# A change to a kernel

A Trainium2 kernel in raw Bass. Each change is traced through the code before it is run; then its result is given, and at the end why.

## The inputs

From the reference program:

~~~python
kernel_name = 'mk_rec_standalone_d1_rec_r8_82b683'
~~~

The reference program's inputs, by name, type and shape:

~~~text
r_x_num: float32 [512, 13]
r_x_cat: int32 [512, 26]
L0_rec_bias: float32 [1]
L0_rec_w_num: float32 [13, 1]
L0_rec_lin_cat: float32 [26, 12500, 1]
L0_rec_v_num: float32 [13, 64]
L0_rec_v_cat: float32 [26, 12500, 64]
L0_rec_W1: float32 [1677, 1024]
L0_rec_b1: float32 [1024]
L0_rec_W2: float32 [1024, 512]
L0_rec_b2: float32 [512]
L0_rec_W3: float32 [512, 256]
L0_rec_b3: float32 [256]
L0_rec_Wo: float32 [256, 1]
L0_rec_bo: float32 [1]
~~~

## The kernel

This version passes the check below.

~~~python
from contextlib import ExitStack
import concourse.bass as bass
from concourse import mybir
P = 128
F32 = mybir.dt.float32
F32R = mybir.dt.float32r
BF16 = mybir.dt.bfloat16
I32 = mybir.dt.int32
ALU = mybir.AluOpType
ACT = mybir.ActivationFunctionType
AX = mybir.AxisListType
NUM = 13
FIELDS, VOCAB, K = 26, 12500, 64
ROW = K + 1
BATCH = 512
TILES = BATCH // P
LAST = TILES - 1
H1, H2, H3 = 1024, 512, 256
CHUNKS = FIELDS * K // P
GROUPS = (CHUNKS + 1) // 2
HALF = 512
QUARTER = 256
STACK = 32
NV = K + 2
NW0, NV0, NX0 = 0, H1, H1 + NV
NSEL0 = NX0 + BATCH
NCOLS = NSEL0 + P
NROWS = 16
W1_ITEMS, W2_ITEMS, W3_ITEMS = CHUNKS, (H1 // P) * H2 // H1, (H2 // P) * H3 // H1
ITEMS = W1_ITEMS + W2_ITEMS + W3_ITEMS
RING = 4
SLOTS = 4
def chunks_of(j):
    return 2 * j, min(2 * j + 2, CHUNKS)
def deepfm_kernel(nc, x_cat, table, numeric, row_consts, weights, out):
    with ExitStack() as ctx:
        def sb(name, shape, dt=F32):
            return ctx.enter_context(nc.sbuf_tensor(name, shape, dt))
        def ps(name, shape):
            return ctx.enter_context(nc.psum_tensor(name, shape, F32))
        def sem(name):
            return ctx.enter_context(nc.semaphore(name))
        cat = sb("cat", [P, TILES, FIELDS], I32)
        wrap = sb("wrap", [P, TILES * FIELDS])
        field_base = sb("field_base", [P, TILES, FIELDS], I32)
        rows = sb("rows", [P, TILES, FIELDS], I32)
        g = sb("g", [P, CHUNKS, 2 * ROW])
        ident = sb("ident", [P, P])
        ident_r = sb("ident_r", [P, P], F32R)
        raw = sb("raw", [P, RING, H1])
        w_hi = sb("w_hi", [P, ITEMS, H1], F32R)
        w_lo = sb("w_lo", [P, ITEMS, H1], F32R)
        num_r = sb("num_r", [P, NCOLS], F32R)
        consts = sb("consts", [P, H3 + 2])
        v_sq = sb("v_sq", [STACK, 1])
        x_hi = sb("x_hi", [P, SLOTS, P], F32R)
        x_lo = sb("x_lo", [P, SLOTS, P], F32R)
        h1t_hi = sb("h1t_hi", [P, H1 // P, P], F32R)
        h1t_lo = sb("h1t_lo", [P, H1 // P, P], F32R)
        h2t_hi = sb("h2t_hi", [P, H2 // P, P], F32R)
        h2t_lo = sb("h2t_lo", [P, H2 // P, P], F32R)
        junk_sq = sb("junk_sq", [P, 2 * P], BF16)
        junk_h3 = sb("junk_h3", [P, H3], BF16)
        junk_fm = sb("junk_fm", [P, K], BF16)
        field_sum = sb("field_sum", [P, 2, GROUPS, ROW])
        sq_sum = sb("sq_sum", [P, 2, GROUPS])
        num_terms = sb("num_terms", [P, TILES, NV + 2])
        lin_const = sb("lin_const", [P, 1])
        num_sq_half = sb("num_sq_half", [P, TILES])
        s_vec = sb("s_vec", [P, ROW])
        s_all = sb("s_all", [P, ROW])
        fm_a = sb("fm_a", [P, 1])
        fm_b = sb("fm_b", [P, 1])
        fm_c = sb("fm_c", [P, 1])
        fm = sb("fm", [P, TILES])
        deep = sb("deep", [P, TILES])
        hidden = sb("hidden", [P, NCOLS])
        h1 = hidden[:, 0:H1]
        h2 = hidden[:, H1:H1 + H2]
        x_sq = hidden[0:STACK, NX0:NX0 + BATCH]
        out_row = raw[0:1, 0, 0:BATCH]
        acc1 = [ps(f"acc1_{i}", [P, HALF]) for i in range(2)]
        xt_ps = [ps(f"xt_ps{i}", [P, HALF]) for i in range(2)]
        ht_ps = [ps(f"ht_ps{i}", [P, HALF]) for i in range(2)]
        acc2 = ps("acc2", [P, HALF])
        acc3 = ps("acc3", [P, HALF])
        twin_ps = [ht_ps[0], ht_ps[1], acc2]
        quarter_ps = [ht_ps[0], ht_ps[1], xt_ps[1], acc1[0]]
        cat_in = [sem(f"cat_in{i}") for i in range(2)]
        num_in = sem("num_in")
        consts_in = sem("consts_in")
        raw_in = [sem(f"raw_in{s}") for s in range(RING)]
        rows_in = [sem(f"rows_in{c}") for c in range(CHUNKS)]
        base_made = sem("base_made")
        zeros_made = sem("zeros_made")
        num_zeroed = sem("num_zeroed")
        ident_made = sem("ident_made")
        ident_r_made = sem("ident_r_made")
        index_step = sem("index_step")
        rows_ready = sem("rows_ready")
        hi_made = sem("hi_made")
        twin_made = sem("twin_made")
        lo_made = sem("lo_made")
        num_hi_made = sem("num_hi_made")
        num_lo_made = sem("num_lo_made")
        squares_made = sem("squares_made")
        num_ps = sem("num_ps")
        num_step = sem("num_step")
        xt_done = sem("xt_done")
        xhi_done = sem("xhi_done")
        xlo_done = sem("xlo_done")
        l1_done = sem("l1_done")
        l1_half0 = sem("l1_half0")
        squared = sem("squared")
        summed = sem("summed")
        relu1a = sem("relu1a")
        relu1b = sem("relu1b")
        h1t_done = sem("h1t_done")
        h1hi_done = sem("h1hi_done")
        h1lo_done = sem("h1lo_done")
        l2_done = sem("l2_done")
        relu2 = sem("relu2")
        relu2b = sem("relu2b")
        h2t_done = sem("h2t_done")
        h2hi_done = sem("h2hi_done")
        h2lo_done = sem("h2lo_done")
        l3_done = sem("l3_done")
        fm_step = sem("fm_step")
        fm_done = sem("fm_done")
        acc3_free = sem("acc3_free")
        deep_done = sem("deep_done")
        row_turned = sem("row_turned")
        result_done = sem("result_done")
        stored = sem("stored")
        block = ctx.enter_context(nc.Block())
        def quarter(q):
            return slice(q * QUARTER, (q + 1) * QUARTER)
        def xt(n):
            return xt_ps[n % 2][:, 0:P]
        def xt_rows(n):
            return xt_ps[n % 2][0:1, P:2 * P]
        def embeddings(j):
            c0, c1 = chunks_of(j)
            return g[:, c0:c1, 1:1 + 2 * K]
        def linear(j):
            c0, c1 = chunks_of(j)
            return g[:, c0:c1, 0:2 * ROW:2 * ROW - 1]
        def chunk_landed(eng, t, c):
            eng.wait_ge(rows_in[c], 32 * (t + 1))
        @block.sync
        def _(sp):
            by_tile = x_cat.rearrange("(t p) f -> p t f", p=P)
            def weight(i):
                if i >= RING:
                    sp.wait_ge(lo_made, 2 * (i - RING + 1))
                sp.dma_start(raw[:, i % RING, :], weights[i]).then_inc(raw_in[i % RING], 16)
            def numeric_stacks(k0, k1):
                for k in range(k0, k1):
                    sp.dma_start(hidden[k * STACK:k * STACK + NROWS, :], numeric).then_inc(num_in, 16)
            sp.dma_start(cat[:, 0, :], x_cat[0:P, :]).then_inc(cat_in[0], 16)
            weight(0)
            weight(1)
            chunk_landed(sp, 0, 0)
            sp.dma_start(cat[:, 1:TILES, :], by_tile[:, 1:TILES, :]).then_inc(cat_in[1], 16)
            weight(2)
            chunk_landed(sp, 0, 1)
            weight(3)
            chunk_landed(sp, 0, 2)
            weight(4)
            weight(5)
            sp.wait_ge(num_zeroed, 1)
            numeric_stacks(0, 2)
            weight(6)
            numeric_stacks(2, 4)
            weight(7)
            sp.dma_start(consts[:, :], row_consts).then_inc(consts_in, 16)
            for i in range(8, ITEMS):
                weight(i)
            flat = out.rearrange("b o -> o b")
            sp.wait_ge(result_done, LAST)
            sp.dma_start(flat[:, 0:LAST * P], out_row[:, 0:LAST * P]).then_inc(stored, 16)
            sp.wait_ge(result_done, TILES)
            sp.dma_start(flat[:, LAST * P:BATCH], out_row[:, LAST * P:BATCH]).then_inc(stored, 16)
            sp.wait_ge(stored, 32)
        @block.gpsimd
        def _(pool):
            pool.iota(field_base[:, :, :], [[0, TILES], [VOCAB, FIELDS]], base=0,
                      channel_multiplier=0).then_inc(base_made, 1)
            pool.memset(ident[:, :], 0.0).then_inc(zeros_made, 1)
            pool.wait_ge(zeros_made, 1)
            pool.affine_select(out=ident[:, :], in_=ident[:, :], compare_op=ALU.not_equal, fill=1.0,
                               base=0, pattern=[[-1, P]], channel_multiplier=1).then_inc(ident_made, 1)
            for t in range(TILES):
                if t < 2:
                    pool.wait_ge(rows_ready, t + 1)
                for c in range(CHUNKS):
                    if t > 0:
                        pool.wait_ge(xt_done, (t - 1) * CHUNKS + c + 1)
                        if c % 2 == 0:
                            pool.wait_ge(squared, (t - 1) * GROUPS + c // 2 + 1)
                            pool.wait_ge(summed, 2 * ((t - 1) * GROUPS + c // 2 + 1))
                    for a in range(2):
                        pool.indirect_dma_start(
                            g[:, c, a * ROW:(a + 1) * ROW], None, table,
                            bass.IndirectOffsetOnAxis(rows[:, t, 2 * c + a:2 * c + a + 1], 0))\
                            .then_inc(rows_in[c], 16)
        @block.scalar
        def _(act):
            def high_part(i):
                act.wait_ge(raw_in[i % RING], 16 * (i // RING + 1))
                act.activation(w_hi[:, i, :], raw[:, i % RING, :], ACT.Copy).then_inc(hi_made, 1)
            def x_high(t, c):
                n = t * CHUNKS + c
                if n >= SLOTS:
                    act.wait_ge(l1_done, n - SLOTS + 1)
                act.wait_ge(xt_done, n + 1)
                act.activation(x_hi[:, n % SLOTS, :], xt(n), ACT.Copy).then_inc(xhi_done, 1)
            def squares(t, j):
                c0, c1 = chunks_of(j)
                for c in range(c0, c1):
                    chunk_landed(act, t, c)
                if j == 0 and t >= 2:
                    act.wait_ge(fm_done, t - 1)
                if t * GROUPS + j > 0:
                    act.wait_ge(squared, t * GROUPS + j)
                act.activation(junk_sq[:, 0:(c1 - c0) * P], embeddings(j), ACT.Square,
                               accum_out=sq_sum[:, t % 2, j:j + 1]).then_inc(squared, 1)
            def numeric_high():
                act.wait_ge(num_in, 64)
                act.activation(num_r[:, :], hidden[:, :], ACT.Copy).then_inc(num_hi_made, 1)
                act.activation(junk_h3[0:STACK, 0:K], hidden[0:STACK, NV0:NV0 + K], ACT.Square,
                               accum_out=v_sq[:, :]).then_inc(squares_made, 1)
            def numeric_squares():
                act.wait_ge(num_lo_made, 3)
                act.activation(x_sq, x_sq, ACT.Square).then_inc(squares_made, 1)
            def hidden1_relu(t):
                act.wait_ge(l1_half0, t + 1)
                act.activation(h1[:, 0:HALF], acc1[0][:, :], ACT.Relu).then_inc(relu1a, 1)
            def hidden1_high(t, a):
                act.wait_ge(h1t_done, 2 * t + a + 1)
                act.activation(h1t_hi[:, 4 * a:4 * a + 4, :], ht_ps[a][:, :], ACT.Copy)\
                   .then_inc(h1hi_done, 1)
            def hidden2_relu(t):
                act.wait_ge(l2_done, t + 1)
                act.activation(h2, acc2[:, :], ACT.Relu).then_inc(relu2, 1)
            def hidden2_high(t):
                act.wait_ge(h2t_done, t + 1)
                act.activation(h2t_hi[:, :, :], ht_ps[0][:, :], ACT.Copy).then_inc(h2hi_done, 1)
            act.wait_ge(ident_made, 1)
            act.activation(ident_r[:, :], ident[:, :], ACT.Copy).then_inc(ident_r_made, 1)
            high_part(0)
            high_part(1)
            for c in range(CHUNKS):
                x_high(0, c)
                if c + 2 <= W1_ITEMS + 1:
                    high_part(c + 2)
                if c % 2 or c == CHUNKS - 1:
                    squares(0, c // 2)
                if c == 7:
                    numeric_high()
                if c == 9:
                    numeric_squares()
            hidden1_relu(0)
            x_high(1, 0)
            high_part(15)
            x_high(1, 1)
            squares(1, 0)
            high_part(16)
            x_high(1, 2)
            high_part(17)
            x_high(1, 3)
            squares(1, 1)
            x_high(1, 4)
            hidden1_high(0, 0)
            hidden1_high(0, 1)
            x_high(1, 5)
            squares(1, 2)
            x_high(1, 6)
            hidden2_relu(0)
            x_high(1, 7)
            squares(1, 3)
            hidden2_high(0)
            for c in range(8, CHUNKS):
                x_high(1, c)
                if c % 2 or c == CHUNKS - 1:
                    squares(1, c // 2)
            for t in range(2, TILES):
                hidden1_relu(t - 1)
                x_high(t, 0)
                hidden1_high(t - 1, 0)
                hidden1_high(t - 1, 1)
                x_high(t, 1)
                squares(t, 0)
                x_high(t, 2)
                hidden2_relu(t - 1)
                x_high(t, 3)
                squares(t, 1)
                hidden2_high(t - 1)
                for c in range(4, CHUNKS):
                    x_high(t, c)
                    if c % 2 or c == CHUNKS - 1:
                        squares(t, c // 2)
            act.wait_ge(l1_half0, TILES)
            for q in range(2):
                act.activation(h1[:, quarter(q)], acc1[0][:, quarter(q)], ACT.Relu).then_inc(relu1a, 1)
            for q in range(4):
                act.wait_ge(h1t_done, 2 * LAST + q + 1)
                act.activation(h1t_hi[:, 2 * q:2 * q + 2, :], quarter_ps[q][:, 0:QUARTER], ACT.Copy)\
                   .then_inc(h1hi_done, 1)
            act.wait_ge(l2_done, TILES)
            act.activation(hidden[:, H1:H1 + QUARTER], acc2[:, 0:QUARTER], ACT.Relu).then_inc(relu2, 1)
            for a in range(2):
                act.wait_ge(h2t_done, TILES + a)
                act.activation(h2t_hi[:, 2 * a:2 * a + 2, :], ht_ps[a][:, 0:2 * P], ACT.Copy)\
                   .then_inc(h2hi_done, 1)
        @block.vector
        def _(dve):
            flat = cat[:, :, :].rearrange("p t f -> p (t f)")
            all_rows = rows[:, :, :].rearrange("p t f -> p (t f)")
            base = field_base[:, :, :].rearrange("p t f -> p (t f)")
            def row_numbers(cols, step):
                dve.tensor_scalar(wrap[:, cols], flat[:, cols], 0.0, float(VOCAB), ALU.is_lt, ALU.mult)\
                   .then_inc(index_step, 1)
                dve.wait_ge(index_step, step + 1)
                dve.scalar_tensor_tensor(wrap[:, cols], flat[:, cols], -float(VOCAB), wrap[:, cols],
                                         ALU.max, ALU.add).then_inc(index_step, 1)
                dve.wait_ge(index_step, step + 2)
                dve.wait_ge(base_made, 1)
                dve.scalar_tensor_tensor(all_rows[:, cols], wrap[:, cols], float(VOCAB - 1), base[:, cols],
                                         ALU.min, ALU.add).then_inc(rows_ready, 1)
            def low_part(d):
                i, cols = d // 2, slice(d % 2 * HALF, (d % 2 + 1) * HALF)
                dve.wait_ge(twin_made, d + 1)
                dve.tensor_tensor(w_lo[:, i, cols], raw[:, i % RING, cols], twin_ps[d % 3][:, :],
                                  ALU.subtract).then_inc(lo_made, 1)
            def numeric_low(parts, cols):
                tile = num_r[parts, cols]
                dve.tensor_tensor(tile, hidden[parts, cols], tile.bitcast(F32), ALU.subtract)\
                   .then_inc(num_lo_made, 1)
            def numeric_terms():
                dve.wait_ge(num_ps, 1)
                terms = acc3[:, 0:TILES * (NV + 2)].rearrange("p (t v) -> p t v", t=TILES)
                dve.tensor_copy(num_terms[:, :, 0:NV + 1], terms[:, :, 0:NV + 1])\
                   .then_inc(acc3_free, 1)
                dve.wait_ge(consts_in, 16)
                dve.tensor_tensor(lin_const[:, :], consts[:, H3:H3 + 1], consts[:, H3 + 1:H3 + 2],
                                  ALU.add).then_inc(num_step, 1)
                dve.wait_ge(acc3_free, 1)
                dve.wait_ge(num_step, 1)
                dve.tensor_scalar(num_sq_half[:, :], num_terms[:, :, NV], -0.5, lin_const[:, :],
                                  ALU.mult, ALU.add).then_inc(num_step, 1)
                dve.wait_ge(num_step, 2)
                dve.tensor_tensor(num_terms[:, :, K], num_terms[:, :, K], num_sq_half[:, :],
                                  ALU.add).then_inc(num_step, 1)
            def x_low(t, c):
                n = t * CHUNKS + c
                dve.wait_ge(xhi_done, n + 1)
                dve.tensor_tensor(x_lo[:, n % SLOTS, :], xt(n), x_hi[:, n % SLOTS, :].bitcast(F32),
                                  ALU.subtract).then_inc(xlo_done, 1)
            def sums(t, j):
                for c in range(*chunks_of(j)):
                    chunk_landed(dve, t, c)
                dve.tensor_reduce(field_sum[:, t % 2, j, 0:K],
                                  embeddings(j).rearrange("p c (a k) -> p k c a", a=2),
                                  AX.XY, ALU.add).then_inc(summed, 1)
                dve.tensor_reduce(field_sum[:, t % 2, j, K:ROW], linear(j), AX.XY, ALU.add)\
                   .then_inc(summed, 1)
            def hidden1_relu(t):
                dve.wait_ge(l1_done, (t + 1) * CHUNKS)
                dve.tensor_scalar(h1[:, HALF:H1], acc1[1][:, :], 0.0, None, ALU.max).then_inc(relu1b, 1)
            def hidden1_low(t, a):
                dve.wait_ge(h1hi_done, 2 * t + a + 1)
                dve.tensor_tensor(h1t_lo[:, 4 * a:4 * a + 4, :],
                                  ht_ps[a][:, :].rearrange("p (c b) -> p c b", b=P),
                                  h1t_hi[:, 4 * a:4 * a + 4, :].bitcast(F32), ALU.subtract)\
                   .then_inc(h1lo_done, 1)
            def hidden2_low(t):
                dve.wait_ge(h2hi_done, t + 1)
                dve.tensor_tensor(h2t_lo[:, :, :], ht_ps[0][:, :].rearrange("p (c b) -> p c b", b=P),
                                  h2t_hi[:, :, :].bitcast(F32), ALU.subtract).then_inc(h2lo_done, 1)
            def interactions(t):
                dve.wait_ge(summed, 2 * (t + 1) * GROUPS)
                dve.tensor_reduce(s_vec[:, :], field_sum[:, t % 2, :, :].rearrange("p j k -> p k j"), AX.X,
                                  ALU.add).then_inc(fm_step, 1)
                dve.wait_ge(fm_step, 5 * t + 1)
                dve.tensor_tensor(s_all[:, :], s_vec[:, :], num_terms[:, t, 0:ROW], ALU.add)\
                   .then_inc(fm_step, 1)
                dve.wait_ge(squared, (t + 1) * GROUPS)
                dve.tensor_reduce(fm_b[:, :], sq_sum[:, t % 2, :], AX.X, ALU.add).then_inc(fm_step, 1)
                dve.wait_ge(fm_step, 5 * t + 3)
                dve.tensor_tensor_reduce(junk_fm[:, :], s_all[:, 0:K], s_all[:, 0:K], 0.5, 0.0,
                                         ALU.mult, ALU.add, fm_a[:, :]).then_inc(fm_step, 1)
                dve.scalar_tensor_tensor(fm_c[:, :], fm_b[:, :], -0.5, s_all[:, K:ROW],
                                         ALU.mult, ALU.add).then_inc(fm_step, 1)
                dve.wait_ge(fm_step, 5 * t + 5)
                dve.tensor_tensor(fm[:, t:t + 1], fm_c[:, :], fm_a[:, :], ALU.add).then_inc(fm_done, 1)
            def deep_sum(t):
                dve.wait_ge(l3_done, t + 1)
                dve.scalar_tensor_tensor(junk_h3[:, :], acc3[:, 0:H3], 0.0, consts[:, 0:H3],
                                         ALU.max, ALU.mult, accum_out=deep[:, t:t + 1])\
                   .then_inc(deep_done, 1)
            def result_row(t, n):
                dve.wait_ge(row_turned, t + 1)
                dve.tensor_copy(out_row[:, t * P:(t + 1) * P], xt_rows(n)).then_inc(result_done, 1)
            dve.wait_ge(cat_in[0], 16)
            row_numbers(slice(0, FIELDS), 0)
            dve.memset(hidden[:, :], 0.0).then_inc(num_zeroed, 1)
            low_part(0)
            low_part(1)
            for c in range(CHUNKS):
                x_low(0, c)
                if c == 2:
                    dve.wait_ge(cat_in[1], 16)
                    row_numbers(slice(FIELDS, TILES * FIELDS), 2)
                low_part(2 * c + 2)
                low_part(2 * c + 3)
                if c % 2 or c == CHUNKS - 1:
                    sums(0, c // 2)
                if c == 7:
                    dve.wait_ge(num_hi_made, 1)
                    numeric_low(slice(2 * STACK, P), slice(0, NX0))
                if c == 8:
                    numeric_low(slice(STACK, 2 * STACK), slice(NX0, NCOLS))
                    numeric_low(slice(2 * STACK, 3 * STACK), slice(NX0, NCOLS))
                if c == 11:
                    numeric_terms()
            hidden1_relu(0)
            x_low(1, 0)
            low_part(28)
            low_part(29)
            x_low(1, 1)
            low_part(30)
            low_part(31)
            x_low(1, 2)
            low_part(32)
            low_part(33)
            x_low(1, 3)
            low_part(34)
            low_part(35)
            sums(1, 0)
            sums(1, 1)
            x_low(1, 4)
            dve.wait_ge(num_step, 3)
            interactions(0)
            hidden1_low(0, 0)
            hidden1_low(0, 1)
            x_low(1, 5)
            sums(1, 2)
            x_low(1, 6)
            x_low(1, 7)
            sums(1, 3)
            hidden2_low(0)
            x_low(1, 8)
            x_low(1, 9)
            sums(1, 4)
            x_low(1, 10)
            deep_sum(0)
            x_low(1, 11)
            sums(1, 5)
            x_low(1, 12)
            sums(1, 6)
            result_row(0, CHUNKS + 11)
            for t in range(2, TILES):
                hidden1_relu(t - 1)
                x_low(t, 0)
                hidden1_low(t - 1, 0)
                hidden1_low(t - 1, 1)
                x_low(t, 1)
                interactions(t - 1)
                sums(t, 0)
                x_low(t, 2)
                x_low(t, 3)
                sums(t, 1)
                hidden2_low(t - 1)
                x_low(t, 4)
                x_low(t, 5)
                sums(t, 2)
                x_low(t, 6)
                deep_sum(t - 1)
                x_low(t, 7)
                sums(t, 3)
                x_low(t, 8)
                result_row(t - 1, t * CHUNKS + 7)
                for c in range(9, CHUNKS):
                    x_low(t, c)
                    if c % 2 or c == CHUNKS - 1:
                        sums(t, c // 2)
            dve.wait_ge(l1_done, TILES * CHUNKS)
            for q in range(2, 4):
                dve.tensor_scalar(h1[:, quarter(q)], acc1[1][:, quarter(q - 2)], 0.0, None, ALU.max)\
                   .then_inc(relu1b, 1)
            for q in range(4):
                dve.wait_ge(h1hi_done, 2 * LAST + q + 1)
                dve.tensor_tensor(h1t_lo[:, 2 * q:2 * q + 2, :],
                                  quarter_ps[q][:, 0:QUARTER].rearrange("p (c b) -> p c b", b=P),
                                  h1t_hi[:, 2 * q:2 * q + 2, :].bitcast(F32), ALU.subtract)\
                   .then_inc(h1lo_done, 1)
            interactions(LAST)
            dve.wait_ge(l2_done, TILES + 1)
            dve.tensor_scalar(hidden[:, H1 + QUARTER:H1 + H2], xt_ps[0][:, 0:QUARTER], 0.0, None, ALU.max)\
               .then_inc(relu2b, 1)
            for a in range(2):
                dve.wait_ge(h2hi_done, TILES + a)
                dve.tensor_tensor(h2t_lo[:, 2 * a:2 * a + 2, :],
                                  ht_ps[a][:, 0:2 * P].rearrange("p (c b) -> p c b", b=P),
                                  h2t_hi[:, 2 * a:2 * a + 2, :].bitcast(F32), ALU.subtract)\
                   .then_inc(h2lo_done, 1)
            deep_sum(LAST)
            result_row(LAST, 1)
        @block.tensor
        def _(pe):
            halves = [(acc1[a], slice(a * HALF, (a + 1) * HALF)) for a in range(2)]
            pick = num_r[:, NSEL0:NCOLS]
            def twin(i):
                pe.wait_ge(hi_made, i + 1)
                for a in range(2):
                    d = 2 * i + a
                    if d >= 3:
                        pe.wait_ge(lo_made, d - 2)
                    pe.matmul(twin_ps[d % 3][:, :], ident_r[:, :], w_hi[:, i, a * HALF:(a + 1) * HALF],
                              start=True, stop=True).then_inc(twin_made, 1)
            def turn_rows(t, c):
                n = t * CHUNKS + c
                if n >= 2:
                    pe.wait_ge(xlo_done, n - 1)
                chunk_landed(pe, t, c)
                pe.transpose(xt(n), g[:, c, 1:1 + P], ident[:, :]).then_inc(xt_done, 1)
            def layer1_a(t, c):
                n = t * CHUNKS + c
                if c == 0 and t > 0:
                    pe.wait_ge(relu1a, t)
                    pe.wait_ge(relu1b, t)
                pe.wait_ge(xhi_done, n + 1)
                for acc, w in halves:
                    pe.matmul(acc[:, :], x_hi[:, n % SLOTS, :], w_hi[:, c, w], start=(c == 0), stop=False)
            def layer1_b(t, c):
                n = t * CHUNKS + c
                if t == 0:
                    pe.wait_ge(lo_made, 2 * (c + 1))
                for acc, w in halves:
                    pe.matmul(acc[:, :], x_hi[:, n % SLOTS, :], w_lo[:, c, w], start=False, stop=False)
                pe.wait_ge(xlo_done, n + 1)
                for acc, w in halves:
                    mm = pe.matmul(acc[:, :], x_lo[:, n % SLOTS, :], w_hi[:, c, w], start=False, stop=False)
                mm.then_inc(l1_done, 1)
            def layer1_last(t):
                c = CHUNKS - 1
                n = t * CHUNKS + c
                if t == 0:
                    pe.wait_ge(lo_made, 2 * (c + 1))
                pe.wait_ge(xhi_done, n + 1)
                for a, (acc, w) in enumerate(halves):
                    pe.matmul(acc[:, :], x_hi[:, n % SLOTS, :], w_hi[:, c, w], start=False, stop=False)
                    pe.matmul(acc[:, :], x_hi[:, n % SLOTS, :], w_lo[:, c, w], start=False, stop=False)
                    if a == 0:
                        pe.wait_ge(xlo_done, n + 1)
                    pe.matmul(acc[:, :], x_lo[:, n % SLOTS, :], w_hi[:, c, w], start=False, stop=True)\
                        .then_inc(l1_half0 if a == 0 else l1_done, 1)
            def layer1_numeric(t):
                for acc, w in halves:
                    pe.matmul(acc[:, :], num_r[:, NX0 + t * P:NX0 + (t + 1) * P], num_r[:, w],
                              start=False, stop=False)
            def step(t, c):
                layer1_a(t, c)
                turn_rows(t, c + 1)
                layer1_b(t, c)
            def numeric_terms():
                pe.wait_ge(num_lo_made, 3)
                pe.wait_ge(squares_made, 2)
                for t in range(TILES):
                    at = t * (NV + 2)
                    pe.matmul(acc3[:, at:at + NV], num_r[:, NX0 + t * P:NX0 + (t + 1) * P],
                              num_r[:, NV0:NV0 + NV], start=True, stop=True)
                    mm = pe.matmul(acc3[:, at + NV:at + NV + 1], x_sq[:, t * P:(t + 1) * P], v_sq[:, :],
                                   start=True, stop=True)
                mm.then_inc(num_ps, 1)
            def turn_hidden1(t):
                for a, relu in enumerate((relu1a, relu1b)):
                    pe.wait_ge(relu, t + 1)
                    if t == 0:
                        pe.wait_ge(lo_made, 2 * ITEMS)
                    elif a == 0:
                        pe.wait_ge(h2lo_done, t)
                    else:
                        pe.wait_ge(h1lo_done, 2 * t)
                    for c in range(4):
                        mm = pe.transpose(ht_ps[a][:, c * P:(c + 1) * P],
                                          h1[:, a * HALF + c * P:a * HALF + (c + 1) * P], ident[:, :])
                    mm.then_inc(h1t_done, 1)
            def layer2(t, half):
                if half == 0:
                    if t > 0:
                        pe.wait_ge(relu2, t)
                    pe.matmul(acc2[:, :], pick, num_r[:, 0:H2], start=True, stop=False)
                chunks = [(c, W1_ITEMS + c // 2, slice(c % 2 * H2, (c % 2 + 1) * H2))
                          for c in range(4 * half, 4 * half + 4)]
                pe.wait_ge(h1hi_done, 2 * t + half + 1)
                for c, i, w in chunks:
                    pe.matmul(acc2[:, :], h1t_hi[:, c, :], w_hi[:, i, w], start=False, stop=False)
                    pe.matmul(acc2[:, :], h1t_hi[:, c, :], w_lo[:, i, w], start=False, stop=False)
                pe.wait_ge(h1lo_done, 2 * t + half + 1)
                for c, i, w in chunks:
                    mm = pe.matmul(acc2[:, :], h1t_lo[:, c, :], w_hi[:, i, w], start=False,
                                   stop=(c == H1 // P - 1))
                if half == 1:
                    mm.then_inc(l2_done, 1)
            def turn_hidden2(t):
                pe.wait_ge(relu2, t + 1)
                pe.wait_ge(h1lo_done, 2 * t + 1)
                for c in range(4):
                    mm = pe.transpose(ht_ps[0][:, c * P:(c + 1) * P], h2[:, c * P:(c + 1) * P],
                                      ident[:, :])
                mm.then_inc(h2t_done, 1)
            i3 = W1_ITEMS + W2_ITEMS
            def layer3_high(chunks):
                for c in chunks:
                    w = slice(c * H3, (c + 1) * H3)
                    pe.matmul(acc3[:, 0:H3], h2t_hi[:, c, :], w_hi[:, i3, w], start=False, stop=False)
                    pe.matmul(acc3[:, 0:H3], h2t_hi[:, c, :], w_lo[:, i3, w], start=False, stop=False)
            def layer3_low(chunks, last):
                for c in chunks:
                    mm = pe.matmul(acc3[:, 0:H3], h2t_lo[:, c, :], w_hi[:, i3, c * H3:(c + 1) * H3],
                                   start=False, stop=(last and c == H2 // P - 1))
                return mm
            def layer3_bias(t):
                if t == 0:
                    pe.wait_ge(acc3_free, 1)
                else:
                    pe.wait_ge(deep_done, t)
                pe.matmul(acc3[:, 0:H3], pick, num_r[:, H2:H2 + H3], start=True, stop=False)
            def layer3(t):
                layer3_bias(t)
                pe.wait_ge(h2hi_done, t + 1)
                layer3_high(range(4))
                pe.wait_ge(h2lo_done, t + 1)
                layer3_low(range(4), True).then_inc(l3_done, 1)
            def result_row(t, n):
                pe.wait_ge(fm_done, t + 1)
                pe.matmul(xt_rows(n), fm[:, t:t + 1], ident[:, :], start=True, stop=False)
                pe.wait_ge(deep_done, t + 1)
                pe.matmul(xt_rows(n), deep[:, t:t + 1], ident[:, :], start=False, stop=True)\
                    .then_inc(row_turned, 1)
            pe.wait_ge(ident_r_made, 1)
            twin(0)
            turn_rows(0, 0)
            for c in range(CHUNKS - 1):
                twin(c + 1)
                step(0, c)
                if c == 10:
                    numeric_terms()
                    layer1_numeric(0)
            twin(CHUNKS)
            layer1_last(0)
            turn_rows(1, 0)
            twin(14)
            step(1, 0)
            twin(15)
            step(1, 1)
            twin(16)
            step(1, 2)
            twin(17)
            step(1, 3)
            turn_hidden1(0)
            layer2(0, 0)
            step(1, 4)
            layer2(0, 1)
            step(1, 5)
            step(1, 6)
            turn_hidden2(0)
            step(1, 7)
            layer3(0)
            step(1, 8)
            layer1_numeric(1)
            step(1, 9)
            step(1, 10)
            layer1_a(1, 11)
            turn_rows(1, 12)
            pe.wait_ge(xlo_done, CHUNKS + 12)
            result_row(0, CHUNKS + 11)
            layer1_b(1, 11)
            layer1_last(1)
            for t in range(2, TILES):
                if t == 2:
                    pe.wait_ge(result_done, 1)
                turn_rows(t, 0)
                turn_hidden1(t - 1)
                layer2(t - 1, 0)
                step(t, 0)
                layer2(t - 1, 1)
                step(t, 1)
                step(t, 2)
                turn_hidden2(t - 1)
                step(t, 3)
                layer3(t - 1)
                step(t, 4)
                layer1_numeric(t)
                step(t, 5)
                step(t, 6)
                layer1_a(t, 7)
                turn_rows(t, 8)
                pe.wait_ge(xlo_done, t * CHUNKS + 8)
                result_row(t - 1, t * CHUNKS + 7)
                layer1_b(t, 7)
                pe.wait_ge(result_done, t)
                for c in range(8, CHUNKS - 1):
                    step(t, c)
                layer1_last(t)
            parts = [(acc2[:, 0:QUARTER], 0), (xt_ps[0][:, 0:QUARTER], QUARTER)]
            def part2(c, at):
                i, w0 = W1_ITEMS + c // 2, c % 2 * H2 + at
                return i, slice(w0, w0 + QUARTER)
            def part2_high(chunks, acc, at):
                for c in chunks:
                    i, w = part2(c, at)
                    pe.matmul(acc, h1t_hi[:, c, :], w_hi[:, i, w], start=False, stop=False)
                    pe.matmul(acc, h1t_hi[:, c, :], w_lo[:, i, w], start=False, stop=False)
            def part2_low(chunks, acc, at):
                for c in chunks:
                    i, w = part2(c, at)
                    mm = pe.matmul(acc, h1t_lo[:, c, :], w_hi[:, i, w], start=False,
                                   stop=(c == H1 // P - 1))
                return mm
            def turn_quarter(q):
                for c in range(2):
                    mm = pe.transpose(quarter_ps[q][:, c * P:(c + 1) * P],
                                      h1[:, (2 * q + c) * P:(2 * q + c + 1) * P], ident[:, :])
                mm.then_inc(h1t_done, 1)
            pe.wait_ge(relu2, LAST)
            for acc, at in parts:
                pe.matmul(acc, pick, num_r[:, at:at + QUARTER], start=True, stop=False)
            pe.wait_ge(h2lo_done, LAST)
            pe.wait_ge(relu1a, TILES)
            turn_quarter(0)
            pe.wait_ge(relu1a, TILES + 1)
            turn_quarter(1)
            pe.wait_ge(relu1b, TILES)
            turn_quarter(2)
            pe.wait_ge(h1hi_done, 2 * LAST + 1)
            for acc, at in parts:
                part2_high(range(0, 2), acc, at)
            pe.wait_ge(relu1b, TILES + 1)
            turn_quarter(3)
            pe.wait_ge(h1hi_done, 2 * LAST + 2)
            for acc, at in parts:
                part2_high(range(2, 4), acc, at)
            pe.wait_ge(h1lo_done, 2 * LAST + 2)
            for acc, at in parts:
                part2_low(range(0, 4), acc, at)
            pe.wait_ge(h1hi_done, 2 * LAST + 4)
            part2_high(range(4, 8), *parts[0])
            pe.wait_ge(h1lo_done, 2 * LAST + 4)
            part2_low(range(4, 8), *parts[0]).then_inc(l2_done, 1)
            part2_high(range(4, 8), *parts[1])
            pe.wait_ge(relu2, TILES)
            for c in range(2):
                mm = pe.transpose(ht_ps[0][:, c * P:(c + 1) * P], h2[:, c * P:(c + 1) * P], ident[:, :])
            mm.then_inc(h2t_done, 1)
            part2_low(range(4, 8), *parts[1]).then_inc(l2_done, 1)
            layer3_bias(LAST)
            pe.wait_ge(h2hi_done, TILES)
            layer3_high(range(0, 2))
            pe.wait_ge(relu2b, 1)
            for c in range(2):
                mm = pe.transpose(ht_ps[1][:, c * P:(c + 1) * P], h2[:, (2 + c) * P:(3 + c) * P], ident[:, :])
            mm.then_inc(h2t_done, 1)
            pe.wait_ge(h2lo_done, TILES)
            layer3_low(range(0, 2), False)
            pe.wait_ge(h2hi_done, TILES + 1)
            layer3_high(range(2, 4))
            pe.wait_ge(h2lo_done, TILES + 1)
            layer3_low(range(2, 4), True).then_inc(l3_done, 1)
            result_row(LAST, 1)
def kernel(r_x_num, r_x_cat, L0_rec_bias, L0_rec_w_num, L0_rec_lin_cat, L0_rec_v_num, L0_rec_v_cat,
           L0_rec_W1, L0_rec_b1, L0_rec_W2, L0_rec_b2, L0_rec_W3, L0_rec_b3, L0_rec_Wo, L0_rec_bo):
    import numpy as np
    import concourse.bacc as bacc
    from concourse.bass_utils import run_bass_kernel_spmd
    f32 = np.float32
    x_num, x_cat = np.asarray(r_x_num), np.ascontiguousarray(r_x_cat)
    W1, W2, W3 = np.asarray(L0_rec_W1), np.asarray(L0_rec_W2), np.asarray(L0_rec_W3)
    v_cat, lin_cat = np.asarray(L0_rec_v_cat), np.asarray(L0_rec_lin_cat)
    table = np.empty((FIELDS, VOCAB, ROW), f32)
    table[0::2, :, 1:], table[0::2, :, :1] = v_cat[0::2], lin_cat[0::2]
    table[1::2, :, :K], table[1::2, :, K:] = v_cat[1::2], lin_cat[1::2]
    table = table.reshape(FIELDS * VOCAB, ROW)
    numeric = np.zeros((NROWS, NCOLS), f32)
    numeric[:NUM, :H1] = W1[:NUM]
    numeric[NUM, :H1] = np.asarray(L0_rec_b1)
    numeric[NUM + 1, :H2] = np.asarray(L0_rec_b2)
    numeric[NUM + 1, H2:H2 + H3] = np.asarray(L0_rec_b3)
    numeric[:NUM, NV0:NV0 + K] = np.asarray(L0_rec_v_num)
    numeric[:NUM, NV0 + K:NV0 + K + 1] = np.asarray(L0_rec_w_num)
    numeric[:NUM, NX0:NSEL0] = x_num.T
    numeric[NUM, NX0:NSEL0] = 1.0
    numeric[NUM + 1, NSEL0:] = 1.0
    row_consts = np.empty((P, H3 + 2), f32)
    row_consts[:, :H3] = np.asarray(L0_rec_Wo)[:, 0]
    row_consts[:, H3] = np.asarray(L0_rec_bias)
    row_consts[:, H3 + 1] = np.asarray(L0_rec_bo)
    weights = np.concatenate([
        W1[NUM:].reshape(W1_ITEMS, P, H1),
        W2.reshape(W2_ITEMS, 2, P, H2).transpose(0, 2, 1, 3).reshape(W2_ITEMS, P, H1),
        W3.reshape(W3_ITEMS, 4, P, H3).transpose(0, 2, 1, 3).reshape(W3_ITEMS, P, H1)])
    arrays = {"x_cat": x_cat, "table": table, "numeric": numeric, "row_consts": row_consts,
              "weights": weights}
    nc = bacc.Bacc("TRN2", target_bir_lowering=False, num_devices=1)
    args = [nc.dram_tensor(f"in_{name}", a.shape, mybir.dt.from_np(a.dtype), kind="ExternalInput").ap()
            for name, a in arrays.items()]
    out = nc.dram_tensor("out", (BATCH, 1), F32, kind="ExternalOutput").ap()
    deepfm_kernel(nc, *args, out)
    r = run_bass_kernel_spmd(nc, [{f"in_{name}": a for name, a in arrays.items()}], core_ids=[0])
    return r.results[0]["out"]
~~~

## The check

Each version is built for the chip and then run in the instruction-level simulator with its race detector on. The run must end, and the outputs must be finite and agree with the reference within bounds. A version can fail by a data race, a semaphore race, a deadlock, NaN or inf, wrong values, a read of memory that it has not written, or a refusal by the build. The simulator fills memory that was never written with NaN and refuses most reads of bytes that still belong to an earlier tile.

## Change 1, to the kernel above

~~~diff
--- before.py
+++ after.py
@@ -29,10 +29,12 @@
 W1_ITEMS, W2_ITEMS, W3_ITEMS = CHUNKS, (H1 // P) * H2 // H1, (H2 // P) * H3 // H1
 ITEMS = W1_ITEMS + W2_ITEMS + W3_ITEMS
 RING = 4
-SLOTS = 4
+SLOTS = 3
+LATE = 1
+LATE0 = FIELDS - LATE
 def chunks_of(j):
     return 2 * j, min(2 * j + 2, CHUNKS)
-def deepfm_kernel(nc, x_cat, table, numeric, row_consts, weights, out):
+def deepfm_kernel(nc, x_cat, late_cat, table, numeric, row_consts, weights, out):
     with ExitStack() as ctx:
         def sb(name, shape, dt=F32):
             return ctx.enter_context(nc.sbuf_tensor(name, shape, dt))
@@ -45,6 +47,8 @@
         field_base = sb("field_base", [P, TILES, FIELDS], I32)
         rows = sb("rows", [P, TILES, FIELDS], I32)
         g = sb("g", [P, CHUNKS, 2 * ROW])
+        g_late = sb("g_late", [P, 1, 2 * ROW])
+        late_row = sb("late_row", [1, LATE * P], I32)
         ident = sb("ident", [P, P])
         ident_r = sb("ident_r", [P, P], F32R)
         raw = sb("raw", [P, RING, H1])
@@ -79,6 +83,7 @@
         h2 = hidden[:, H1:H1 + H2]
         x_sq = hidden[0:STACK, NX0:NX0 + BATCH]
         out_row = raw[0:1, 0, 0:BATCH]
+        late_wrap = num_terms[:, :, :].rearrange("p t v -> p (t v)")[0:1, 0:LATE * P]
         acc1 = [ps(f"acc1_{i}", [P, HALF]) for i in range(2)]
         xt_ps = [ps(f"xt_ps{i}", [P, HALF]) for i in range(2)]
         ht_ps = [ps(f"ht_ps{i}", [P, HALF]) for i in range(2)]
@@ -87,6 +92,10 @@
         twin_ps = [ht_ps[0], ht_ps[1], acc2]
         quarter_ps = [ht_ps[0], ht_ps[1], xt_ps[1], acc1[0]]
         cat_in = [sem(f"cat_in{i}") for i in range(2)]
+        late_cat_in = sem("late_cat_in")
+        late_step = sem("late_step")
+        late_ready = sem("late_ready")
+        late_in = sem("late_in")
         num_in = sem("num_in")
         consts_in = sem("consts_in")
         raw_in = [sem(f"raw_in{s}") for s in range(RING)]
@@ -139,14 +148,19 @@
             return xt_ps[n % 2][:, 0:P]
         def xt_rows(n):
             return xt_ps[n % 2][0:1, P:2 * P]
-        def embeddings(j):
-            c0, c1 = chunks_of(j)
-            return g[:, c0:c1, 1:1 + 2 * K]
-        def linear(j):
-            c0, c1 = chunks_of(j)
-            return g[:, c0:c1, 0:2 * ROW:2 * ROW - 1]
+        def rows_of(t, c0, c1):
+            return g_late[:, :, :] if t == LAST and c1 == CHUNKS else g[:, c0:c1, :]
+        def embeddings(t, j):
+            return rows_of(t, *chunks_of(j))[:, :, 1:1 + 2 * K]
+        def linear(t, j):
+            return rows_of(t, *chunks_of(j))[:, :, 0:2 * ROW:2 * ROW - 1]
         def chunk_landed(eng, t, c):
-            eng.wait_ge(rows_in[c], 32 * (t + 1))
+            if t == LAST and c == CHUNKS - 1:
+                eng.wait_ge(late_in, 16 * LATE * P)
+                if LATE == 1:
+                    eng.wait_ge(rows_in[c], 32 * LAST + 16)
+            else:
+                eng.wait_ge(rows_in[c], 32 * (t + 1))
         @block.sync
         def _(sp):
             by_tile = x_cat.rearrange("(t p) f -> p t f", p=P)
@@ -162,6 +176,7 @@
             weight(1)
             chunk_landed(sp, 0, 0)
             sp.dma_start(cat[:, 1:TILES, :], by_tile[:, 1:TILES, :]).then_inc(cat_in[1], 16)
+            sp.dma_start(late_row[:, :], late_cat).then_inc(late_cat_in, 16)
             weight(2)
             chunk_landed(sp, 0, 1)
             weight(3)
@@ -174,8 +189,19 @@
             numeric_stacks(2, 4)
             weight(7)
             sp.dma_start(consts[:, :], row_consts).then_inc(consts_in, 16)
+            numbers = [sp.alloc_register(f"late_number{i}") for i in range(STACK)]
+            def late_rows(first, end):
+                for n in range(first, min(end, LATE * P)):
+                    if n % STACK == 0:
+                        sp.load(numbers, late_row[0:1, n:n + STACK])
+                    a, p = 2 - LATE + n // P, n % P
+                    sp.dma_start(g_late[p:p + 1, 0, a * ROW:(a + 1) * ROW],
+                                 table[bass.ds(sp.snap(numbers[n % STACK]), 1), :]).then_inc(late_in, 16)
+            sp.wait_ge(late_ready, LATE)
             for i in range(8, ITEMS):
                 weight(i)
+                late_rows(4 * (i - 8), 4 * (i - 7))
+            late_rows(4 * (ITEMS - 8), LATE * P)
             flat = out.rearrange("b o -> o b")
             sp.wait_ge(result_done, LAST)
             sp.dma_start(flat[:, 0:LAST * P], out_row[:, 0:LAST * P]).then_inc(stored, 16)
@@ -193,15 +219,16 @@
             for t in range(TILES):
                 if t < 2:
                     pool.wait_ge(rows_ready, t + 1)
-                for c in range(CHUNKS):
-                    if t > 0:
+                for c in range(CHUNKS - (LATE == 2 and t == LAST)):
+                    late = t == LAST and c == CHUNKS - 1
+                    if t > 0 and not late:
                         pool.wait_ge(xt_done, (t - 1) * CHUNKS + c + 1)
                         if c % 2 == 0:
                             pool.wait_ge(squared, (t - 1) * GROUPS + c // 2 + 1)
                             pool.wait_ge(summed, 2 * ((t - 1) * GROUPS + c // 2 + 1))
-                    for a in range(2):
+                    for a in range(1 if late else 2):
                         pool.indirect_dma_start(
-                            g[:, c, a * ROW:(a + 1) * ROW], None, table,
+                            rows_of(t, c, c + 1)[:, 0, a * ROW:(a + 1) * ROW], None, table,
                             bass.IndirectOffsetOnAxis(rows[:, t, 2 * c + a:2 * c + a + 1], 0))\
                             .then_inc(rows_in[c], 16)
         @block.scalar
@@ -223,7 +250,7 @@
                     act.wait_ge(fm_done, t - 1)
                 if t * GROUPS + j > 0:
                     act.wait_ge(squared, t * GROUPS + j)
-                act.activation(junk_sq[:, 0:(c1 - c0) * P], embeddings(j), ACT.Square,
+                act.activation(junk_sq[:, 0:(c1 - c0) * P], embeddings(t, j), ACT.Square,
                                accum_out=sq_sum[:, t % 2, j:j + 1]).then_inc(squared, 1)
             def numeric_high():
                 act.wait_ge(num_in, 64)
@@ -328,6 +355,18 @@
                 dve.wait_ge(base_made, 1)
                 dve.scalar_tensor_tensor(all_rows[:, cols], wrap[:, cols], float(VOCAB - 1), base[:, cols],
                                          ALU.min, ALU.add).then_inc(rows_ready, 1)
+            def late_row_numbers():
+                dve.wait_ge(late_cat_in, 16)
+                dve.tensor_scalar(late_wrap, late_row[:, :], 0.0, float(VOCAB), ALU.is_lt, ALU.mult)\
+                   .then_inc(late_step, 1)
+                dve.wait_ge(late_step, 1)
+                dve.scalar_tensor_tensor(late_wrap, late_row[:, :], -float(VOCAB), late_wrap,
+                                         ALU.max, ALU.add).then_inc(late_step, 1)
+                dve.wait_ge(late_step, 2)
+                for a in range(LATE):
+                    cols = slice(a * P, (a + 1) * P)
+                    dve.tensor_scalar(late_row[:, cols], late_wrap[:, cols], float(VOCAB - 1),
+                                      float((LATE0 + a) * VOCAB), ALU.min, ALU.add).then_inc(late_ready, 1)
             def low_part(d):
                 i, cols = d // 2, slice(d % 2 * HALF, (d % 2 + 1) * HALF)
                 dve.wait_ge(twin_made, d + 1)
@@ -361,9 +400,9 @@
                 for c in range(*chunks_of(j)):
                     chunk_landed(dve, t, c)
                 dve.tensor_reduce(field_sum[:, t % 2, j, 0:K],
-                                  embeddings(j).rearrange("p c (a k) -> p k c a", a=2),
+                                  embeddings(t, j).rearrange("p c (a k) -> p k c a", a=2),
                                   AX.XY, ALU.add).then_inc(summed, 1)
-                dve.tensor_reduce(field_sum[:, t % 2, j, K:ROW], linear(j), AX.XY, ALU.add)\
+                dve.tensor_reduce(field_sum[:, t % 2, j, K:ROW], linear(t, j), AX.XY, ALU.add)\
                    .then_inc(summed, 1)
             def hidden1_relu(t):
                 dve.wait_ge(l1_done, (t + 1) * CHUNKS)
@@ -412,6 +451,8 @@
                 if c == 2:
                     dve.wait_ge(cat_in[1], 16)
                     row_numbers(slice(FIELDS, TILES * FIELDS), 2)
+                if c == 3:
+                    late_row_numbers()
                 low_part(2 * c + 2)
                 low_part(2 * c + 3)
                 if c % 2 or c == CHUNKS - 1:
@@ -524,7 +565,7 @@
                 if n >= 2:
                     pe.wait_ge(xlo_done, n - 1)
                 chunk_landed(pe, t, c)
-                pe.transpose(xt(n), g[:, c, 1:1 + P], ident[:, :]).then_inc(xt_done, 1)
+                pe.transpose(xt(n), rows_of(t, c, c + 1)[:, 0, 1:1 + P], ident[:, :]).then_inc(xt_done, 1)
             def layer1_a(t, c):
                 n = t * CHUNKS + c
                 if c == 0 and t > 0:
@@ -801,7 +842,8 @@
         W1[NUM:].reshape(W1_ITEMS, P, H1),
         W2.reshape(W2_ITEMS, 2, P, H2).transpose(0, 2, 1, 3).reshape(W2_ITEMS, P, H1),
         W3.reshape(W3_ITEMS, 4, P, H3).transpose(0, 2, 1, 3).reshape(W3_ITEMS, P, H1)])
-    arrays = {"x_cat": x_cat, "table": table, "numeric": numeric, "row_consts": row_consts,
+    late_cat = np.ascontiguousarray(x_cat[LAST * P:, LATE0:].T).reshape(1, LATE * P)
+    arrays = {"x_cat": x_cat, "late_cat": late_cat, "table": table, "numeric": numeric, "row_consts": row_consts,
               "weights": weights}
     nc = bacc.Bacc("TRN2", target_bir_lowering=False, num_devices=1)
     args = [nc.dram_tensor(f"in_{name}", a.shape, mybir.dt.from_np(a.dtype), kind="ExternalInput").ap()
~~~

### Trace

1. Hunks in order.
- `SLOTS = 3`, `LATE = 1`, `LATE0 = 25`: x_hi/x_lo ring depth; new constants.
- Signature gains `late_cat`.
- New SBUF: `g_late` [128,1,130] fp32 and `late_row` [1,128] int32.
- `late_wrap`: partition 0, first 128 columns of `num_terms`.
- Four semaphores: `late_cat_in`, `late_step`, `late_ready`, `late_in`.
- `rows_of`, `embeddings(t, j)`, `linear(t, j)`: tile 3, chunk 12 reads from `g_late`.
- `chunk_landed`: for (3,12) waits `late_in` 2048 and `rows_in[12]` 112.
- SP: loads `late_row`, then 32 registers, then 128 one-row DMAs.
- Pool: chunk 12 of tile 3 issues one gather into `g_late`, without its former waits.
- ACT Square and DVE sums take the new views; DVE adds `late_row_numbers` at c == 3; PE transposes from `rows_of`.
- Host builds `late_cat`.

2. Space, in bytes per partition. cat, wrap, field_base, rows 1664; g 6760; ident pair 1024; raw 16384; w_hi and w_lo 147456; num_r 6920; consts 1032; v_sq 4; x pair 4096; h1t pair 8192; h2t pair 4096; junk 1152; field_sum 3640; sq_sum 56; num_terms 1088; lin_const and num_sq_half 20; s_vec and s_all 520; fm_a/b/c 12; fm and deep 32; hidden 6920. That is 211068. The change takes 1024 from the x pair and adds 520 + 512, giving 211076. The Trainium skill's SBUF page gives about 208 KiB usable, 212992. Some 1.9 KB remains, enough for small alignment padding.

3. Ring of three. Can x_hi slot n%3 be overwritten too early? `act.wait_ge(l1_done, n - SLOTS + 1)` for n = 3 waits 1, so chunk 0 has been multiplied. For n = 17 it waits 15, chunks 0..14, the last user of slot 2 being n = 14. For n = 51 it waits 49, chunks 0..48. layer1_b(n-3) itself waited for `xlo_done`, so DVE's read of the slot is over too, and x_low(n) follows `xhi_done` n+1, which protects x_lo.

4. Could the shallower ring deadlock? `turn_rows(c+1)` sits in step c, after layer1_b(c-1). x_high(c+1) needs only chunks through c-2 complete, all earlier on PE. Around x_high(1,4) (n = 17) the requirement is chunk (1,1), before `turn_hidden1(0)`. At tile ends, x_high(t,0) needs (t-1,10), before `layer1_last`. No cycle.

5. Index arithmetic. SP fills `late_row` and raises `late_cat_in` to 16; DVE waits 16. First op writes `late_wrap`, `late_step` 1; second reads and writes it after that wait, `late_step` 2; third writes `late_row` after waiting 2. Values reach 312500 + 12499 = 324999, below 2^24, so exact. `float((LATE0 + a) * VOCAB)` is field 25's base. One `late_ready` increment matches `sp.wait_ge(late_ready, LATE)`.

6. Does `late_wrap` meet `num_terms`? num_terms has 272 columns per partition, so 128 fit. Its first real write is at c == 11, on DVE. Between them, DVE waits on `twin_made`, which PE raises after `lo_made` values from DVE ops later than the c == 3 ones. So the scratch use has finished.

7. Is the SP wait reachable? Before it, weight(7) waits `lo_made` 8, reached by low_part(7) at c = 2. `late_row_numbers` runs at c = 3 before low_part(8), which is the first low part needing item 4, already requested. PE reaches turn_rows(0,3) in step(0,2) with twin(3), whose weights were issued. No cycle.

8. Late DMAs. i = 8 issues n = 0..3, i = 16 issues n = 32..35, i = 17 issues 36..39, and the tail 40..127. Register loads occur at n = 0, 32, 64, 96. With LATE = 1, a = 1, so columns 65..129 of partition n are filled. All 128 increments of 16 make 2048; readers want only the total, so completion order among them is harmless. Partition 127 is the last. `sp.snap(...)` is the stated way to turn a register into a value. Register capacity and the exact `load` rules are not visible here.

9. Other half of `g_late`. Pool's gather takes a = 0, `rows[:, 3, 24:25]`, into columns 0..64. No earlier reader or writer of those bytes exists, so data reuse needs no wait. Columns 0 and 129 carry the two linear terms; 1..128 the embeddings. The host packs odd fields with linear last, so the halves match.

10. What goes with the removed Pool waits? Formerly chunk 12 of tile 3 waited `xt_done` 39, `squared` 21 and `summed` 42. Besides protecting `g`, these proved that PE, ACT and DVE had all passed their tile 2 waits on `rows_in[12]`. Now `if t > 0 and not late:` skips them, while the gather still does `.then_inc(rows_in[c], 16)` on the same semaphore.

11. Counts on `rows_in[12]`: after tile 1 it is 64. Tile 2 issues two gathers, making 80 and 96. The late gather adds 16 for 112. PE's turn_rows(2,12), ACT's squares(2,6) and DVE's sums(2,6) each wait `32 * (t + 1)` = 96. Does any other wait order the late gather behind them? In tile 3, c = 11 waits `xt_done` 38, which is (2,11); c = 10 waits `squared` 20 and `summed` 40, group 5 of tile 2. None covers group 6 or (2,12). Thus the late gather can be in flight while those waits for 96 are open.

12. Can Pool queue order close it? The Trainium skill's DMA page says completion of separate DMAs is not ordered across the 16 engines, and that two in-flight DMAs sharing a semaphore can fill each other's count. SWDGE posts +1 from each engine: fast engines' late increments can replace a slow engine's missing tile 2 increment. Then 96 is seen while part of `g[:, 12, ...]` is still old. No line excludes it. The final wait for 112 is a total and sound.

13. Weighing. Arithmetic, space, ring and SP progress hold. The fault is the third gather's increment on `rows_in[12]`, unordered with three waits for 96. It may leave values correct on a typical schedule, but a race detector looking at increments and waits should report it. Residual doubt lies in whether the detector treats one Pool queue as ordered, and in unseen register limits on SP. The forecast is a semaphore race.

Verdict before the run: it fails with a semaphore race (chance of passing: 22 in 100).

### Result

The version failed with a semaphore race.

~~~text
SemaphoreRace: Pool (I-1398) increments semaphore 124:rows_in12 from 96 to 112 and is not ordered after PE (I-2852)'s wait for it >= 96, which can be met by Pool (I-1296) (incremented it to 80), Pool (I-1299) (incremented it to 96) and also by Pool (I-1299) (incremented it to 96) and this update: on hardware the wait may pass after either.
~~~

## Trying a fix

Steps 10 and 11 found it: Pool (I-1398) is the late gather taking `rows_in12` from 96 to 112; PE (I-2852) is `turn_rows(2, 12)` waiting for 96; I-1296 and I-1299 are tile 2's gathers. The late gather needs its own semaphore.

~~~diff
--- before.py
+++ after.py
@@ -97,4 +97,5 @@
         late_ready = sem("late_ready")
         late_in = sem("late_in")
+        late_gather_in = sem("late_gather_in")
         num_in = sem("num_in")
         consts_in = sem("consts_in")
@@ -159,5 +160,5 @@
                 eng.wait_ge(late_in, 16 * LATE * P)
                 if LATE == 1:
-                    eng.wait_ge(rows_in[c], 32 * LAST + 16)
+                    eng.wait_ge(late_gather_in, 16)
             else:
                 eng.wait_ge(rows_in[c], 32 * (t + 1))
@@ -231,5 +232,5 @@
                             rows_of(t, c, c + 1)[:, 0, a * ROW:(a + 1) * ROW], None, table,
                             bass.IndirectOffsetOnAxis(rows[:, t, 2 * c + a:2 * c + a + 1], 0))\
-                            .then_inc(rows_in[c], 16)
+                            .then_inc(late_gather_in if late else rows_in[c], 16)
         @block.scalar
         def _(act):
~~~

`rows_in[12]` now ends at 96, so only tile 2's gathers can meet the waits of PE, ACT and DVE for 96. `late_gather_in` gets one increment, and its readers wait for the full 16, beside 2048 on `late_in`. The early gather still needs no removed wait, since `g_late` has no earlier user. One more semaphore is the only new cost. The remaining doubt is a hidden fault in SP's register loads or row DMAs. Chance of passing: 88 in 100.

The patched version passed the check.

The run confirms that with `late_gather_in` the reported race is gone and no other shows in the simulator; the patched version was not run on a chip. It cures the fault and adds no order, giving up nothing of the change but one more semaphore. The cause's "needs its own semaphore" is too strong: restoring the dropped waits would also order the increment. The `LATE == 2` branch was not run.

## Why change 1 failed

Rule: on a semaphore raised by DMAs, an increment that a wait for at least a count did not count must be ordered after that wait, or after the increments that the wait counted. The message reports that the first order is missing. The second is missing too, since nothing orders the increments of two gathers across the DMA engines.

Before the change, the waits for `xt_done` 39, `squared` 21 and `summed` 42 ordered the increment after the tile 2 waits of PE, ACT and DVE.

A chip could be harmed too. The Trainium skill's page "DMA: Bandwidth & Descriptors" says per-engine increments of two DMAs in flight can fill one count early, so stale bytes of `g[:, 12, ...]` could be read.

The trace in hindsight. Steps 10 to 12 decided it, and they hold. The space total of 211076 bytes, the ring values and the late-row trips agree when recounted.

Step 8 left register capacity and the rules of `load` open. The patched version keeps those lines, so build and simulator accept them. Step 13's doubt, whether the checker takes one Pool queue as ordered, is settled by the message: it lets tile 2's second gather and the late update together meet the wait for 96. Step 2's padding allowance was a guess that the patched version bears out.

To carry over. When a DMA is moved to a fresh buffer and its buffer-reuse waits are dropped, check whether those waits also kept its increment behind older waits on the same semaphore; if so, count what the new increment can now meet.
